# Filler matmuls on the tensor engine in the banded attention stage, with a zeroed operand and a shared PSUM destination

A Trainium2 kernel in raw Bass, reviewed for correctness before it was run.

## The reference

~~~python
import numpy as np
import jax
import jax.numpy as jnp
def _softmax(x, axis=-1):
    return jax.nn.softmax(x, axis=axis)
def _gelu(x):
    return jax.nn.gelu(x, approximate=True)
def _silu(x):
    return jax.nn.silu(x)
def _sigmoid(x):
    return jax.nn.sigmoid(x)
def _layernorm(x, axis=-1, eps=1e-05):
    m = jnp.mean(x, axis=axis, keepdims=True)
    v = jnp.var(x, axis=axis, keepdims=True)
    return (x - m) / jnp.sqrt(v + eps)
def _scatter_add(tgt, idx, src, axis=0):
    return tgt.at[idx].add(src)
def _segment_sum(src, seg, n):
    return jax.ops.segment_sum(src, seg, n)
kernel_name = 'mk_hybrid_d1_jaxref_r8_0e3858'
def setup_inputs(seed: int=0):
    np.random.seed(seed)
    _w = jnp.asarray
    def _L0_attn_a_setup():
        import jax, jax.numpy as jnp
        import numpy as np
        EMBED_DIM = 128
        NUM_HEADS = 16
        HEAD_DIM = EMBED_DIM // NUM_HEADS
        CHUNK_SIZE = 10
        LEFT_CONTEXT = 25
        RIGHT_CONTEXT = 0
        NEG_INF = -1e+30
        def chunk_attention_mask(seq_len: int) -> jnp.ndarray:
            i = jnp.arange(seq_len)[:, None]
            j = jnp.arange(seq_len)[None, :]
            chunk_start = i // CHUNK_SIZE * CHUNK_SIZE
            chunk_end = jnp.minimum(chunk_start + CHUNK_SIZE, seq_len)
            in_chunk = (j >= chunk_start) & (j < chunk_end)
            in_left = (j >= i - LEFT_CONTEXT) & (j < chunk_start)
            in_right = (j >= chunk_end) & (j < jnp.minimum(seq_len, i + RIGHT_CONTEXT + 1))
            allowed = in_chunk | in_left | in_right
            return jnp.where(allowed, 0.0, NEG_INF).astype(jnp.float32)
        key = jax.random.key(seed)
        ks = jax.random.split(key, 9)
        B, S, E = (2, 256, EMBED_DIM)
        s = 1.0 / np.sqrt(E)
        return {'hidden_states': jax.random.normal(ks[0], (B, S, E), jnp.float32), 'Wq': jax.random.normal(ks[1], (E, E), jnp.float32) * s, 'bq': jax.random.normal(ks[2], (E,), jnp.float32) * 0.02, 'Wk': jax.random.normal(ks[3], (E, E), jnp.float32) * s, 'bk': jax.random.normal(ks[4], (E,), jnp.float32) * 0.02, 'Wv': jax.random.normal(ks[5], (E, E), jnp.float32) * s, 'bv': jax.random.normal(ks[6], (E,), jnp.float32) * 0.02, 'Wo': jax.random.normal(ks[7], (E, E), jnp.float32) * s, 'bo': jax.random.normal(ks[8], (E,), jnp.float32) * 0.02}
    _L0_attn_a_in = _L0_attn_a_setup()
    def _L0_attn_b_setup():
        import jax, jax.numpy as jnp
        import numpy as np
        N_HEADS = 16
        key = jax.random.key(seed)
        ks = jax.random.split(key, 9)
        B, S, E = (2, 256, 128)
        s = 1.0 / np.sqrt(E)
        return {'x': jax.random.normal(ks[0], (B, S, E), jnp.float32), 'Wq': jax.random.normal(ks[1], (E, E), jnp.float32) * s, 'bq': jax.random.normal(ks[2], (E,), jnp.float32) * 0.01, 'Wk': jax.random.normal(ks[3], (E, E), jnp.float32) * s, 'bk': jax.random.normal(ks[4], (E,), jnp.float32) * 0.01, 'Wv': jax.random.normal(ks[5], (E, E), jnp.float32) * s, 'bv': jax.random.normal(ks[6], (E,), jnp.float32) * 0.01, 'Wo': jax.random.normal(ks[7], (E, E), jnp.float32) * s, 'bo': jax.random.normal(ks[8], (E,), jnp.float32) * 0.01}
    _L0_attn_b_in = _L0_attn_b_setup()
    def _L0_ffn_setup():
        import jax, jax.numpy as jnp
        import numpy as np
        N_EXPERTS = 32
        TOP_K = 8
        N_GROUP = 4
        TOPK_GROUP = 2
        ROUTED_SCALING = 2.5
        def _gate(x, gate_w, gate_bias):
            T, E = (x.shape[0], gate_w.shape[0])
            logits = jnp.einsum('th,eh->te', x, gate_w)
            scores = jax.nn.sigmoid(logits)
            scores_choice = scores + gate_bias[None, :]
            grp = scores_choice.reshape(T, N_GROUP, E // N_GROUP)
            top2, _ = jax.lax.top_k(grp, 2)
            group_scores = top2.sum(-1)
            _, grp_idx = jax.lax.top_k(group_scores, TOPK_GROUP)
            group_mask = jax.nn.one_hot(grp_idx, N_GROUP, dtype=scores.dtype).sum(1)
            expert_mask = jnp.repeat(group_mask, E // N_GROUP, axis=1)
            masked = jnp.where(expert_mask > 0, scores_choice, 0.0)
            _, topk_idx = jax.lax.top_k(masked, TOP_K)
            topk_w = jnp.take_along_axis(scores, topk_idx, axis=1)
            topk_w = topk_w / (topk_w.sum(-1, keepdims=True) + 1e-20)
            topk_w = topk_w * ROUTED_SCALING
            return (topk_idx, topk_w)
        def _mlp(x, wg, wu, wd):
            return jnp.einsum('...i,hi->...h', jax.nn.silu(jnp.einsum('...h,ih->...i', x, wg)) * jnp.einsum('...h,ih->...i', x, wu), wd)
        key = jax.random.key(seed)
        ks = jax.random.split(key, 9)
        B, S, H, I = (2, 64, 128, 64)
        w = 0.02
        return {'hidden_states': jax.random.normal(ks[0], (B, S, H), jnp.float32), 'gate_w': jax.random.normal(ks[1], (N_EXPERTS, H), jnp.float32) * w, 'gate_bias': jax.random.normal(ks[2], (N_EXPERTS,), jnp.float32) * w, 'expert_gate': jax.random.normal(ks[3], (N_EXPERTS, I, H), jnp.float32) * w, 'expert_up': jax.random.normal(ks[4], (N_EXPERTS, I, H), jnp.float32) * w, 'expert_down': jax.random.normal(ks[5], (N_EXPERTS, H, I), jnp.float32) * w, 'shared_gate': jax.random.normal(ks[6], (2 * I, H), jnp.float32) * w, 'shared_up': jax.random.normal(ks[7], (2 * I, H), jnp.float32) * w, 'shared_down': jax.random.normal(ks[8], (H, 2 * I), jnp.float32) * w}
    _L0_ffn_in = _L0_ffn_setup()
    _d = {'L0_attn_a_hidden_states': _L0_attn_a_in['hidden_states'], 'L0_attn_a_Wq': _L0_attn_a_in['Wq'], 'L0_attn_a_bq': _L0_attn_a_in['bq'], 'L0_attn_a_Wk': _L0_attn_a_in['Wk'], 'L0_attn_a_bk': _L0_attn_a_in['bk'], 'L0_attn_a_Wv': _L0_attn_a_in['Wv'], 'L0_attn_a_bv': _L0_attn_a_in['bv'], 'L0_attn_a_Wo': _L0_attn_a_in['Wo'], 'L0_attn_a_bo': _L0_attn_a_in['bo'], 'L0_attn_b_Wq': _L0_attn_b_in['Wq'], 'L0_attn_b_bq': _L0_attn_b_in['bq'], 'L0_attn_b_Wk': _L0_attn_b_in['Wk'], 'L0_attn_b_bk': _L0_attn_b_in['bk'], 'L0_attn_b_Wv': _L0_attn_b_in['Wv'], 'L0_attn_b_bv': _L0_attn_b_in['bv'], 'L0_attn_b_Wo': _L0_attn_b_in['Wo'], 'L0_attn_b_bo': _L0_attn_b_in['bo'], 'L0_ffn_gate_w': _L0_ffn_in['gate_w'], 'L0_ffn_gate_bias': _L0_ffn_in['gate_bias'], 'L0_ffn_expert_gate': _L0_ffn_in['expert_gate'], 'L0_ffn_expert_up': _L0_ffn_in['expert_up'], 'L0_ffn_expert_down': _L0_ffn_in['expert_down'], 'L0_ffn_shared_gate': _L0_ffn_in['shared_gate'], 'L0_ffn_shared_up': _L0_ffn_in['shared_up'], 'L0_ffn_shared_down': _L0_ffn_in['shared_down']}
    _x0 = _d['L0_attn_a_hidden_states']
    _d['L0_attn_a_hidden_states'] = jax.random.normal(jax.random.fold_in(jax.random.key(seed), 1), (4, 1024, 128), dtype=_x0.dtype)
    del _x0
    return _d
def reference(L0_attn_a_hidden_states, L0_attn_a_Wq, L0_attn_a_bq, L0_attn_a_Wk, L0_attn_a_bk, L0_attn_a_Wv, L0_attn_a_bv, L0_attn_a_Wo, L0_attn_a_bo, L0_attn_b_Wq, L0_attn_b_bq, L0_attn_b_Wk, L0_attn_b_bk, L0_attn_b_Wv, L0_attn_b_bv, L0_attn_b_Wo, L0_attn_b_bo, L0_ffn_gate_w, L0_ffn_gate_bias, L0_ffn_expert_gate, L0_ffn_expert_up, L0_ffn_expert_down, L0_ffn_shared_gate, L0_ffn_shared_up, L0_ffn_shared_down):
    def _L0_attn_a_ref(hidden_states, Wq, bq, Wk, bk, Wv, bv, Wo, bo):
        import jax, jax.numpy as jnp
        import numpy as np
        EMBED_DIM = 128
        NUM_HEADS = 16
        HEAD_DIM = EMBED_DIM // NUM_HEADS
        CHUNK_SIZE = 10
        LEFT_CONTEXT = 25
        RIGHT_CONTEXT = 0
        NEG_INF = -1e+30
        def chunk_attention_mask(seq_len: int) -> jnp.ndarray:
            i = jnp.arange(seq_len)[:, None]
            j = jnp.arange(seq_len)[None, :]
            chunk_start = i // CHUNK_SIZE * CHUNK_SIZE
            chunk_end = jnp.minimum(chunk_start + CHUNK_SIZE, seq_len)
            in_chunk = (j >= chunk_start) & (j < chunk_end)
            in_left = (j >= i - LEFT_CONTEXT) & (j < chunk_start)
            in_right = (j >= chunk_end) & (j < jnp.minimum(seq_len, i + RIGHT_CONTEXT + 1))
            allowed = in_chunk | in_left | in_right
            return jnp.where(allowed, 0.0, NEG_INF).astype(jnp.float32)
        B, S, E = hidden_states.shape
        H, D = (NUM_HEADS, HEAD_DIM)
        scaling = D ** (-0.5)
        def proj(x, W, b):
            y = jnp.einsum('bse,fe->bsf', x, W) + b
            return y.reshape(B, S, H, D).transpose(0, 2, 1, 3)
        q = proj(hidden_states, Wq, bq) * scaling
        k = proj(hidden_states, Wk, bk)
        v = proj(hidden_states, Wv, bv)
        scores = jnp.einsum('bhsd,bhtd->bhst', q, k)
        scores = scores + chunk_attention_mask(S)[None, None]
        probs = jax.nn.softmax(scores, axis=-1)
        out = jnp.einsum('bhst,bhtd->bhsd', probs, v)
        out = out.transpose(0, 2, 1, 3).reshape(B, S, E)
        out = jnp.einsum('bse,fe->bsf', out, Wo) + bo
        return out
    def _L0_attn_b_ref(x, Wq, bq, Wk, bk, Wv, bv, Wo, bo):
        import jax, jax.numpy as jnp
        import numpy as np
        N_HEADS = 16
        B, S, E = x.shape
        H = N_HEADS
        D = E // H
        q = (x @ Wq.T + bq).reshape(B, S, H, D)
        k = (x @ Wk.T + bk).reshape(B, S, H, D)
        v = (x @ Wv.T + bv).reshape(B, S, H, D)
        scores = jnp.einsum('bqnd,bknd->bnqk', q, k) / jnp.sqrt(jnp.float32(D))
        attn = jax.nn.softmax(scores, axis=1)
        out = jnp.einsum('bnqk,bknd->bnqd', attn, v)
        out = out.transpose(0, 2, 1, 3).reshape(B, S, E)
        return out @ Wo.T + bo
    def _L0_ffn_ref(hidden_states, gate_w, gate_bias, expert_gate, expert_up, expert_down, shared_gate, shared_up, shared_down):
        import jax, jax.numpy as jnp
        import numpy as np
        N_EXPERTS = 32
        TOP_K = 8
        N_GROUP = 4
        TOPK_GROUP = 2
        ROUTED_SCALING = 2.5
        def _gate(x, gate_w, gate_bias):
            T, E = (x.shape[0], gate_w.shape[0])
            logits = jnp.einsum('th,eh->te', x, gate_w)
            scores = jax.nn.sigmoid(logits)
            scores_choice = scores + gate_bias[None, :]
            grp = scores_choice.reshape(T, N_GROUP, E // N_GROUP)
            top2, _ = jax.lax.top_k(grp, 2)
            group_scores = top2.sum(-1)
            _, grp_idx = jax.lax.top_k(group_scores, TOPK_GROUP)
            group_mask = jax.nn.one_hot(grp_idx, N_GROUP, dtype=scores.dtype).sum(1)
            expert_mask = jnp.repeat(group_mask, E // N_GROUP, axis=1)
            masked = jnp.where(expert_mask > 0, scores_choice, 0.0)
            _, topk_idx = jax.lax.top_k(masked, TOP_K)
            topk_w = jnp.take_along_axis(scores, topk_idx, axis=1)
            topk_w = topk_w / (topk_w.sum(-1, keepdims=True) + 1e-20)
            topk_w = topk_w * ROUTED_SCALING
            return (topk_idx, topk_w)
        def _mlp(x, wg, wu, wd):
            return jnp.einsum('...i,hi->...h', jax.nn.silu(jnp.einsum('...h,ih->...i', x, wg)) * jnp.einsum('...h,ih->...i', x, wu), wd)
        orig_shape = hidden_states.shape
        H = orig_shape[-1]
        residuals = hidden_states
        x = hidden_states.reshape(-1, H)
        topk_idx, topk_w = _gate(x, gate_w, gate_bias)
        g = jnp.einsum('th,eih->eti', x, expert_gate)
        u = jnp.einsum('th,eih->eti', x, expert_up)
        outs = jnp.einsum('eti,ehi->eth', jax.nn.silu(g) * u, expert_down)
        outs_t = jnp.transpose(outs, (1, 0, 2))
        gathered = jnp.take_along_axis(outs_t, topk_idx[:, :, None], axis=1)
        final = (gathered * topk_w[:, :, None]).sum(1)
        shared = _mlp(residuals, shared_gate, shared_up, shared_down)
        return final.reshape(orig_shape) + shared
    x = L0_attn_a_hidden_states
    x = x + _L0_attn_a_ref(_layernorm(x, axis=-1), L0_attn_a_Wq, L0_attn_a_bq, L0_attn_a_Wk, L0_attn_a_bk, L0_attn_a_Wv, L0_attn_a_bv, L0_attn_a_Wo, L0_attn_a_bo)
    x = x + _L0_ffn_ref(_layernorm(x, axis=-1), L0_ffn_gate_w, L0_ffn_gate_bias, L0_ffn_expert_gate, L0_ffn_expert_up, L0_ffn_expert_down, L0_ffn_shared_gate, L0_ffn_shared_up, L0_ffn_shared_down)
    x = x + _L0_attn_b_ref(_layernorm(x, axis=-1), L0_attn_b_Wq, L0_attn_b_bq, L0_attn_b_Wk, L0_attn_b_bk, L0_attn_b_Wv, L0_attn_b_bv, L0_attn_b_Wo, L0_attn_b_bo)
    x = x + _L0_ffn_ref(_layernorm(x, axis=-1), L0_ffn_gate_w, L0_ffn_gate_bias, L0_ffn_expert_gate, L0_ffn_expert_up, L0_ffn_expert_down, L0_ffn_shared_gate, L0_ffn_shared_up, L0_ffn_shared_down)
    return x
_drawn_inputs = setup_inputs
def setup_inputs(seed=0):
    import zlib
    import numpy as np
    out = dict(_drawn_inputs(seed))
    spreads = {}
    factors = {'L0_attn_a_bq': 3.86,
     'L0_attn_a_bk': 64.0,
     'L0_attn_b_bq': 6.746,
     'L0_attn_b_bk': 6.889,
     'L0_attn_b_bo': 21.548,
     'L0_ffn_gate_w': 8.0,
     'L0_ffn_gate_bias': 8.0,
     'L0_ffn_expert_gate': 8.0,
     'L0_ffn_expert_up': 8.0,
     'L0_ffn_expert_down': 8.0,
     'L0_ffn_shared_gate': 7.723,
     'L0_ffn_shared_up': 7.866,
     'L0_ffn_shared_down': 7.821}
    for name, (base, spread) in spreads.items():
        noise = np.random.default_rng([zlib.crc32(name.encode()), seed]).standard_normal(out[name].shape)
        drawn = base * np.exp(spread * noise) if base else spread * noise
        out[name] = jnp.asarray(drawn.astype(out[name].dtype))
    for name, factor in factors.items():
        out[name] = (out[name] * factor).astype(out[name].dtype)
    return out
~~~

## The kernel before

This version passed the check below.

Parts that the change does not touch are left out, as marked.

~~~python
from contextlib import ExitStack
import numpy as np
import concourse.bass as bass
from concourse import mybir
F32 = mybir.dt.float32
F16 = mybir.dt.float16
BF16 = mybir.dt.bfloat16
ALU = mybir.AluOpType
ACT = mybir.ActivationFunctionType
AX = mybir.AxisListType
P = 128
B, S, E = 4, 1024, 128
T = B * S
NT = T // P
BT = S // P
NH, D = 16, 8
NG, GH = 4, 4
BLK = 512
NBLK = T // BLK
TB = BLK // P
SCALE = float(D) ** -0.5
EPS = 1e-5
CHUNK, LEFT = 10, 25
QT = 100
KW = QT + LEFT
NQT = -(-S // QT)
QPAD = NQT * QT
KPAD = QPAD + LEFT
HH = NH // 2
VA = D + 1
QS = 64
VSLOT = 32
NEXP, INTER = 32, 64
NPAIR = NEXP // 2
EGRP, EPG = 4, 8
TOPG = 2
ROUTED = 2.5
BIG = 1e30
WSCALE = 16.0
ASCALE = 4.0
NU = NPAIR + 1
ONE = 1
# ... lines 43 to 51 left out
class Mem:
# ... lines 53 to 58 left out
    def sb(self, name, shape, dt=F32):
        return self.ctx.enter_context(self.nc.sbuf_tensor(f"{self.stage}_{name}", shape, dt))
    def ps(self, name, shape, dt=F32):
        return self.ctx.enter_context(self.nc.psum_tensor(f"{self.stage}_{name}", shape, dt))
    def sem(self, name, by=None, credits=0):
        s = self.ctx.enter_context(self.nc.semaphore(f"{self.stage}_{name}"))
# ... lines 65 to 67 left out
    def start(self, eng, name):
        for s, by, credits in self.sems:
            if by == name:
                eng.sem_inc(s, ONE + credits)
def product(pe, out, w, i, hi, lo, start=True, stop=True):
    pe.matmul(out, w[:, i, 0, :], hi, start=start, stop=False)
    pe.matmul(out, w[:, i, 0, :], lo, start=False, stop=False)
# ... lines 75 to 115 left out
def layernorm_transposed(nc, stage, c, x, xnT, pad=0, scores=None):
    with Mem(nc, stage) as m:
# ... lines 118 to 131 left out
        def _(dve):
            m.start(dve, "dve")
            L = Chain(dve, chain).link
# ... lines 135 to 138 left out
                last = dve.bn_aggr(mv[:, t, :], stats[:, t, :])
            L(last)
            dve.tensor_scalar(std[:, :], mv[:, :, 1], EPS, None, ALU.add).then_inc(var_ready, 1)
            dve.wait_ge(std_ready, ONE + 1)
            L(dve.reciprocal(rstd[:, :], std[:, :]))
            def normalise(k, u):
                dve.wait_ge(turned_ready, ONE + k)
                for j in range(TB):
                    t = k * TB + j
                    last = dve.tensor_scalar(xn[:, u, j, :], tile_at(x, t), tile_at(mv, t)[:, 0:1], rstd[:, bass.ds(t, 1)], ALU.subtract, ALU.mult)
                last.then_inc(xn_ready, 1)
            def low_part(k, u):
                dve.wait_ge(high_ready, ONE + k + 1)
                at = bass.ds(k * BLK + pad, BLK)
                dve.tensor_tensor(xnT[:, 1, at], turned[:, u, :], xnT[:, 0, at],
                                  ALU.subtract).then_inc(low_ready, 1)
            def pair_of(k, last):
                for u in range(2):
                    if not (last and u == 1):
                        normalise(k + (u + 1), (u + 1) % 2)
                    low_part(k + u, u)
            normalise(0, 0)
            with dve.Fori(0, NBLK // 2 - 1) as pair:
                pair_of(pair * 2, False)
            pair_of(NBLK - 2, True)
        @block.tensor
        def _(pe):
            m.start(pe, "pe")
            def logits_of(k, u):
                pe.wait_ge(xs_ready, ONE + k + 2)
                pe.wait_ge(logits_read, ONE + k)
                for j in range(TB):
                    last = pe.matmul(logits[:, u, j * NEXP:(j + 1) * NEXP], xs[:, u, j * P:(j + 1) * P],
                                     c["gate_w"][:, :], start=(j == 0), stop=True, skip_group_check=True)
                last.then_inc(logits_ready, 1)
            def pair_of(k, first):
                for u in range(2):
                    pe.wait_ge(xn_ready, ONE + k + u + 1)
                    pe.wait_ge(low_ready, ONE + k + u)
                    for j in range(TB):
                        last = pe.transpose(turned[:, u, j * P:(j + 1) * P], xn[:, u, j, :], c["ident"][:, :])
                    last.then_inc(turned_ready, 1)
                    if scores is not None and not (first and u == 0):
                        logits_of(k + (u - 1), 1 - u)
            pair_of(0, True)
            with pe.Fori(1, NBLK // 2) as pair:
                pair_of(pair * 2, False)
            if scores is not None:
                logits_of(NBLK - 1, 1)
        @block.scalar
        def _(act):
            m.start(act, "act")
            act.wait_ge(var_ready, ONE + 1)
            act.activation(std[:, :], std[:, :], ACT.Sqrt).then_inc(std_ready, 1)
            if scores is not None:
                act.preload_act_table_set("sigmoid_and_others")
            def score_of(k, u):
                act.wait_ge(logits_ready, ONE + k + 1)
                act.activation(scores[:, bass.ds(k * TB, TB), :], logits[:, u, 0:TB * NEXP].rearrange("p (t e) -> p t e", t=TB),
                               ACT.Sigmoid).then_inc(logits_read, 1)
            def pair_of(k, first):
                for u in range(2):
                    act.wait_ge(turned_ready, ONE + k + u + 2)
                    if scores is not None:
                        act.activation(xs[:, u, :], turned[:, u, :], ACT.Copy).then_inc(xs_ready, 1)
                    act.activation(xnT[:, 0, bass.ds(k * BLK + (u * BLK + pad), BLK)], turned[:, u, :], ACT.Copy).then_inc(high_ready, 1)
                    if scores is not None and not (first and u == 0):
                        score_of(k + (u - 1), 1 - u)
            pair_of(0, True)
            with act.Fori(1, NBLK // 2) as pair:
                pair_of(pair * 2, False)
            if scores is not None:
                score_of(NBLK - 1, 1)
class Projections:
    UNITS = 2 * NG * (S // BLK)
    QUNITS = UNITS // 2
    RING = 4
    ON_ACT = 2
    def __init__(self, m, c, att, xnT, by_head, pads, hcols, gcols, banks):
        self.c, self.att, self.xnT, self.banks = c, att, xnT, banks
        self.pad, self.hpad, self.gpad = pads
        self.by_head = "qk".index(by_head)
        self.low_rows = [c["low_q"], c["low_k"]]
        self.high = m.sb("high", [P, self.RING, BLK], F16)
        self.parts = m.sb("parts", [P, 2, BLK], F16)
        self.HB = m.sb("HB", [P, NH, hcols], F16)
        self.GR = m.sb("GR", [P, NG, gcols], F16)
        self.proj_ready, self.high_ready = m.sem("proj_ready", "pe"), m.sem("high_ready", "act")
        self.parts_done, self.parts_ready, self.heads_done = m.sem("parts_done", "dve"), m.sem("parts_ready", "dve"), m.sem("heads_done", "act", 2)
    def unit(self, u):
        g, h = divmod(u // 2, S // BLK)
        return u % 2, g, h
    def clear_pads(self, pool, sem):
        n = 0
        for t, lo, hi in ((self.xnT, 0, self.pad), (self.xnT, self.pad + T, self.xnT.shape[2]), (self.HB, 0, self.hpad),
                          (self.HB, self.hpad + S, self.HB.shape[2]), (self.GR, 0, self.gpad), (self.GR, self.gpad + S, self.GR.shape[2])):
            if hi > lo:
                pool.memset(t[:, :, lo:hi], 0.0).then_inc(sem, 1)
                n += 1
        return n
    def on_pe(self, pe, b):
        for u in range(self.UNITS):
            kind, g, h = self.unit(u)
            at = bass.ds(b * S + (self.pad + h * BLK), BLK)
            bank = self.banks[u % self.RING]
            if u >= self.RING:
                pe.wait_ge(self.parts_done, ONE + b * self.UNITS + u - self.RING + 1)
            weight = (kind ^ self.by_head) * NG + g
            product(pe, bank, self.c[self.att + "parts"], weight, self.xnT[:, 0, at], self.xnT[:, 1, at], stop=False)
            pe.matmul(bank, self.c["bias_parts"][:, "ab".index(self.att[0]), weight, :], self.c["ones2"][:, :],
                      start=False, stop=True).then_inc(self.proj_ready, 1)
    def values_on_pe(self, pe, b, starts, rows, ready):
        w = self.c[self.att + "parts"]
        for i, start in enumerate(starts):
            bank, j = self.banks[i // TB], i % TB
            if j == 0:
                pe.wait_ge(self.parts_done, ONE + (b + 1) * self.UNITS - self.RING + i // TB + 1)
            at = bass.ds(b * S + start, rows)
            out = bank[0:rows, j * P:(j + 1) * P]
            pe.matmul(out, self.xnT[:, 0, at], w[:, 2 * NG, 0, :], start=(j == 0), stop=False, skip_group_check=True)
            pe.matmul(out, self.xnT[:, 0, at], w[:, 2 * NG, 1, :], start=False, stop=False, skip_group_check=True)
            last = pe.matmul(out, self.xnT[:, 1, at], w[:, 2 * NG, 0, :], start=False, stop=True, skip_group_check=True)
            if j == TB - 1 or i == len(starts) - 1:
                last.then_inc(ready, 1)
    def on_act(self, act, b):
        for u in range(self.UNITS):
            kind, g, h = self.unit(u)
            act.wait_ge(self.proj_ready, ONE + b * self.UNITS + u + 1)
            if u >= self.RING:
                act.wait_ge(self.parts_done, ONE + b * self.UNITS + u - self.RING + 1)
            act.activation(self.high[:, u % self.RING, :], self.banks[u % self.RING], ACT.Copy).then_inc(self.high_ready, 1)
            if kind == 1:
                act.wait_ge(self.parts_ready, ONE + b * self.QUNITS + u // 2 + 1)
                for n4 in range(self.ON_ACT):
                    last = act.activation(self.HB[:, GH * g + n4, self.hpad + h * BLK:self.hpad + (h + 1) * BLK], self.parts[:, u // 2 % 2, :],
                                          ACT.Copy, scale=self.c["head_rows"][:, n4:n4 + 1])
                last.then_inc(self.heads_done, 1)
    def on_dve(self, dve, b):
        for u in range(self.UNITS):
            kind, g, h = self.unit(u)
            high, whole = self.high[:, u % self.RING, :], self.banks[u % self.RING]
            dve.wait_ge(self.high_ready, ONE + b * self.UNITS + u + 1)
            if kind == 0:
                dve.wait_ge(self.parts_done, ONE + b * self.UNITS + u)
                dve.wait_ge(self.heads_done, ONE + b * self.QUNITS + u // 2)
                buf = u // 2 % 2
                ch = Chain(dve, self.parts_ready, b * self.QUNITS + u // 2)
                ch.link(dve.scalar_tensor_tensor(self.parts[:, buf, :], high, self.low_rows[self.by_head][:, 0:1], whole, ALU.mult, ALU.add))
                for n4 in range(self.ON_ACT, GH):
                    last = dve.tensor_scalar(self.HB[:, GH * g + n4, self.hpad + h * BLK:self.hpad + (h + 1) * BLK], self.parts[:, buf, :],
                                             self.c["head_rows"][:, n4:n4 + 1], None, ALU.mult)
            else:
                last = dve.scalar_tensor_tensor(self.GR[:, g, self.gpad + h * BLK:self.gpad + (h + 1) * BLK],
                                                high, self.low_rows[1 - self.by_head][:, 0:1], whole, ALU.mult, ALU.add)
            last.then_inc(self.parts_done, 1)
def project_out(pe, c, att, out, attT, n):
    for j in range(TB):
        o = out[:, j * P:(j + 1) * P]
        pe.matmul(o, attT[:, (n * TB + j) * P:(n * TB + j + 1) * P], c[att + "WoT"][:, :], start=(j == 0), stop=False, skip_group_check=True)
        last = pe.matmul(o, c["ones"][0:1, :], c[att + "bo"][0:1, :], start=False, stop=True, skip_group_check=True)
    return last
def banded_attention(nc, c, x, xnT):
    NSTEP = 2 * NQT
    FRONT = NSTEP + 1
    NVG = -(-NQT // TB)
    with Mem(nc, "band") as m:
        score = m.ps("score", [P, 2, 2, BLK])
        turned = m.ps("turned", [P, 2, BLK])
        outp = m.ps("outp", [P, BLK])
        outT = m.ps("outT", [P, BLK])
        pr = Projections(m, c, "a_", xnT, "k", (LEFT, LEFT, 0), KPAD + QT, QPAD + QT, [score[:, u // 2, u % 2, :] for u in range(4)])
        vw = m.sb("vw", [P, NQT * NH, VA])
        shift = m.sb("shift", [P, 2, HH], BF16)
        prob = m.sb("prob", [P, 2, HH, KW])
        probT = m.sb("probT", [P, 2, HH, QT])
        rden = m.sb("rden", [P, NH])
        on = m.sb("on", [P, NH, D])
        attT = m.sb("attT", [P, QPAD])
        cleared, v_ready, v_done = m.sem("cleared", "pool"), m.sem("v_ready", "pe"), m.sem("v_done", "dve")
        score_ready, shift_ready, shifted = m.sem("score_ready", "pe"), m.sem("shift_ready", "dve"), m.sem("shifted", "pe")
        prob_ready, turned_ready = m.sem("prob_ready", "act"), m.sem("turned_ready", "pe", 1)
        probT_ready, half_done = m.sem("probT_ready", "dve"), m.sem("half_done", "pe", 1)
        on_ready, onT_ready, attT_ready = m.sem("on_ready", "dve"), m.sem("onT_ready", "pe"), m.sem("attT_ready", "act")
        proj_ready, added, chain, passed = m.sem("proj_o_ready", "pe"), m.sem("added", "dve"), m.sem("chain", "dve"), m.sem("pe_passed")
        block = m.ctx.enter_context(nc.Block())
        NCLEAR = 6
        @block.gpsimd
        def _(pool):
            m.start(pool, "pool")
            n = pr.clear_pads(pool, cleared)
            pool.memset(vw[:, :, D:VA], 1.0).then_inc(cleared, 1)
            assert n + 1 == NCLEAR
        @block.tensor
        def _(pe):
            m.start(pe, "pe")
            pe.wait_ge(cleared, ONE + NCLEAR)
            def scores_of(t, h):
                for k in range(2):
                    g = 2 * h + k
                    pe.matmul(score[0:QT, h, k, 0:GH * KW].rearrange("p (a w) -> p a w", a=GH), pr.GR[:, g, bass.ds(t * QT, QT)],
                              pr.HB[:, g * GH:(g + 1) * GH, bass.ds(t * QT, KW)], start=True, stop=False, skip_group_check=True)
                for k in range(2):
                    last = pe.matmul(score[0:QT, h, k, 0:GH * KW].rearrange("p (a w) -> p a w", a=GH), c["identb"][0:QT, 0:QT],
                                     tile_at(c["band"], t)[0:QT, :][:, None, :].broadcast_to([QT, GH, KW]),
                                     start=False, stop=False, skip_group_check=True)
                last.then_inc(score_ready, 1)
            def take_maximum(b, t, h):
                pe.wait_ge(shift_ready, ONE + b * FRONT + t * 2 + (h + 1))
                for k in range(2):
                    last = pe.matmul(score[0:QT, h, k, 0:GH * KW].rearrange("p (a w) -> p a w", a=GH), c["identb"][0:QT, 0:QT],
                                     shift[0:QT, h, k * GH:(k + 1) * GH][:, :, None].broadcast_to([QT, GH, KW]),
                                     start=False, stop=True, skip_group_check=True)
                last.then_inc(shifted, 1)
            def turn(step, h):
                pe.wait_ge(prob_ready, ONE + step + 1)
                pe.wait_ge(probT_ready, ONE + step)
                for j in range(HH):
                    last = pe.transpose(turned[0:KW, j // GH, (j % GH) * QT:(j % GH + 1) * QT],
                                        prob[0:QT, h, j, :], c["ident"][0:QT, 0:QT])
                last.then_inc(turned_ready, 1)
            def attend(step, tile, t, h):
                pe.wait_ge(probT_ready, ONE + step + 1)
                if h == 0:
                    pe.wait_ge(on_ready, ONE + tile)
                for j in range(HH):
                    n = HH * h + j
                    last = pe.matmul(outp[0:QT, n * VA:(n + 1) * VA], probT[0:KW, h, j, :], tile_at(vw, t * NH + n)[0:KW, :],
                                     start=(n == 0), stop=True, skip_group_check=True)
                last.then_inc(half_done, 1)
            def turn_output(tile):
                pe.wait_ge(on_ready, ONE + tile + 1)
                pe.wait_ge(attT_ready, ONE + tile)
                pe.transpose(outT[:, 0:QT], on[0:QT, :, :].rearrange("p n d -> p (n d)"),
                             c["ident"][0:QT, 0:QT]).then_inc(onT_ready, 1)
            def tile_of(b, t, first):
                step, tile = b * NSTEP + t * 2, b * NQT + t
                pe.wait_ge(prob_ready, ONE + step)
                scores_of(t, 1)
                take_maximum(b, t, 0)
                if not first:
                    turn(step - 1, 1)
                    attend(step - 2, tile - 1, t - 1, 0)
                pe.wait_ge(prob_ready, ONE + step + 1)
                scores_of(t + 1, 0)
                take_maximum(b, t, 1)
                turn(step, 0)
                if not first:
                    attend(step - 1, tile - 1, t - 1, 1)
                    turn_output(tile - 1)
            with pe.Fori(0, B) as b:
                pe.wait_ge(shift_ready, ONE + b * FRONT)
                pr.on_pe(pe, b)
                pr.values_on_pe(pe, b, [w * QT for w in range(NQT)], KW, v_ready)
                pe.wait_ge(pr.parts_done, ONE + (b + 1) * pr.UNITS)
                pe.wait_ge(pr.heads_done, ONE + (b + 1) * pr.QUNITS + 2)
                pe.wait_ge(v_done, ONE + (b + 1) * NVG)
                pe.wait_ge(added, ONE + b * 2)
                scores_of(0, 0)
                tile_of(b, 0, True)
                with pe.Fori(1, NQT) as t:
                    tile_of(b, t, False)
                end, last_tile = (b + 1) * NSTEP, (b + 1) * NQT - 1
                turn(end - 1, 1)
                attend(end - 2, last_tile, NQT - 1, 0)
                attend(end - 1, last_tile, NQT - 1, 1)
                turn_output(last_tile)
                pe.wait_ge(attT_ready, ONE + (b + 1) * NQT)
                for n, o in enumerate((outp, outT)):
                    project_out(pe, c, "a_", o, attT, n).then_inc(proj_ready, 1)
        @block.scalar
        def _(act):
            m.start(act, "act")
            def exponentials(step, h):
                act.wait_ge(shifted, ONE + step + 1)
                act.wait_ge(turned_ready, ONE + step)
                act.activation(prob[0:QT, h, :, :].rearrange("p (k a) w -> p k (a w)", k=2),
                               score[0:QT, h, :, 0:GH * KW], ACT.Exp, scale=SCALE / ASCALE ** 2).then_inc(prob_ready, 1)
            def copy_output(tile, t):
                act.wait_ge(onT_ready, ONE + tile + 1)
                act.activation(attT[:, bass.ds(t * QT, QT)], outT[:, 0:QT], ACT.Copy).then_inc(attT_ready, 1)
            with act.Fori(0, B) as b:
                pr.on_act(act, b)
                for h in range(2):
                    exponentials(b * NSTEP + h, h)
                act.wait_ge(proj_ready, ONE + b * 2)
                with act.Fori(1, NQT) as t:
                    for h in range(2):
                        exponentials(b * NSTEP + t * 2 + h, h)
                    copy_output(b * NQT + t - 1, t - 1)
                copy_output((b + 1) * NQT - 1, NQT - 1)
        @block.vector
        def _(dve):
            m.start(dve, "dve")
            def largest(b, front, h):
                dve.wait_ge(score_ready, ONE + front + 1)
                dve.wait_ge(shift_ready, ONE + front)
                dve.tensor_reduce(shift[0:QT, h, :].rearrange("p (k a) -> p k a", k=2),
                                  score[0:QT, h, :, 0:GH * KW].rearrange("p k (a w) -> p k a w", a=GH),
                                  AX.X, ALU.max, negate=True).then_inc(shift_ready, 1)
            def copy_turned(step, h):
                dve.wait_ge(turned_ready, ONE + step + 2)
                dve.wait_ge(half_done, ONE + step)
                dve.tensor_copy(probT[0:KW, h, :, :].rearrange("p (k a) q -> p k (a q)", k=2),
                                turned[0:KW, :, 0:GH * QT]).then_inc(probT_ready, 1)
            def divide(tile):
                dve.wait_ge(half_done, ONE + 2 * tile + 3)
                dve.wait_ge(on_ready, ONE + tile)
                o = outp[0:QT, 0:NH * VA].rearrange("p (n v) -> p n v", v=VA)
                ch = Chain(dve, chain, tile)
                ch.link(dve.reciprocal(rden[0:QT, :], o[:, :, D]))
                dve.wait_ge(onT_ready, ONE + tile)
                dve.tensor_tensor(on[0:QT, :, :], o[:, :, 0:D], rden[0:QT, :][:, :, None].broadcast_to([QT, NH, D]),
                                  ALU.mult).then_inc(on_ready, 1)
            def tile_of(b, t, first):
                step, tile, front = b * NSTEP + t * 2, b * NQT + t, b * FRONT + t * 2
                largest(b, front + 1, 1)
                if not first:
                    copy_turned(step - 1, 1)
                largest(b, front + 2, 0)
                copy_turned(step, 0)
                if not first:
                    divide(tile - 1)
            with dve.Fori(0, B) as b:
                dve.wait_ge(onT_ready, ONE + b * NQT)
                pr.on_dve(dve, b)
                for g in range(NVG):
                    n = min(TB, NQT - g * TB)
                    dve.wait_ge(v_ready, ONE + b * NVG + g + 1)
                    for j in range(n):
                        w = g * TB + j
                        last = dve.scalar_tensor_tensor(
                            vw[0:KW, w * NH:(w + 1) * NH, 0:D], pr.banks[g][0:KW, j * E:(j + 1) * E].rearrange("p (n d) -> p n d", n=NH),
                            1 / ASCALE, c["a_bv"][0:KW, :].rearrange("p (n d) -> p n d", n=NH), ALU.mult, ALU.add)
                    last.then_inc(v_done, 1)
                largest(b, b * FRONT, 0)
                tile_of(b, 0, True)
                with dve.Fori(1, NQT) as t:
                    tile_of(b, t, False)
                copy_turned((b + 1) * NSTEP - 1, 1)
                divide((b + 1) * NQT - 1)
                for n, o in enumerate((outp, outT)):
                    dve.wait_ge(proj_ready, ONE + b * 2 + n + 1)
                    xt = x[:, bass.ds(b * BT + n * TB, TB), :]
                    dve.tensor_tensor(xt, xt, o[:, :].rearrange("p (t e) -> p t e", t=TB), ALU.add).then_inc(added, 1)
def head_softmax_attention(nc, c, x, xnT):
    NQ = S // P
    UB = NQ * BT
    FRONT = 2 * UB + 1
    NVG = BT // TB
    LAG, RING = 2, 4
    ON_DVE = 14
    with Mem(nc, "head") as m:
        score = m.ps("score", [P, 2, 2, BLK])
        den = m.ps("den", [P, 2, BLK])
        outp = m.ps("outp", [P, BLK])
        spare = m.ps("spare", [P, BLK])
        pr = Projections(m, c, "b_", xnT, "q", (0, 0, 0), S + P, S, [score[:, u // 2, u % 2, :] for u in range(4)])
        vs = m.sb("vs", [P, BT, (NH + 1) * VSLOT])
        shift = m.sb("shift", [P, 2, QS], BF16)
        ex = m.sb("ex", [P, RING, NH, P])
        half = m.sb("half", [P, 2, NH // 2, P])
        recip = m.sb("recip", [P, 2, P])
        lnd = m.sb("lnd", [P, P])
        outT = m.sb("outT", [P, S])
        cleared, v_ready, v_done = m.sem("cleared", "pool"), m.sem("v_ready", "pe"), m.sem("v_done", "dve")
        score_ready, shift_ready, shifted = m.sem("score_ready", "pe"), m.sem("shift_ready", "dve"), m.sem("shifted", "pe")
        ex_ready, den_ready = m.sem("ex_ready", "act"), m.sem("den_ready", "pe", 1)
        quarter_ready, rest_ready = m.sem("quarter_ready", "pool"), m.sem("rest_ready", "pool", 1)
        recip_ready, prob_ready = m.sem("recip_ready", "act", 1), m.sem("prob_ready", "dve", 1)
        av_done, outT_ready = m.sem("av_done", "pe", RING - 1), m.sem("outT_ready", "act")
        proj_ready, added = m.sem("proj_o_ready", "pe"), m.sem("added", "dve")
        vs_cleared = m.sem("vs_cleared", "dve")
        act_chain, pool_chain = m.sem("act_chain", "act"), m.sem("pool_chain", "pool")
        block = m.ctx.enter_context(nc.Block())
        NCLEAR = 1
        @block.gpsimd
        def _(pool):
            m.start(pool, "pool")
            n = pr.clear_pads(pool, cleared)
            assert n == NCLEAR
            def sum_heads(unit, kt):
                e, hf = ex[:, kt % RING, :, :], half[:, kt % 2, :, :]
                ch = Chain(pool, pool_chain, unit)
                pool.wait_ge(ex_ready, ONE + 2 * unit + 2)
                pool.wait_ge(den_ready, ONE + unit)
                ch.link(pool.tensor_tensor(hf, e[:, 0:8, :], e[:, 8:16, :], ALU.add))
                pool.tensor_tensor(hf[:, 0:4, :], hf[:, 0:4, :], hf[:, 4:8, :], ALU.add).then_inc(quarter_ready, 1)
            def weigh_rest(unit, kt):
                pool.wait_ge(recip_ready, ONE + unit + 2)
                e = ex[:, kt % RING, ON_DVE:, :]
                pool.tensor_tensor(e, e, recip[:, kt % 2, :][:, None, :].broadcast_to([P, NH - ON_DVE, P]),
                                   ALU.mult).then_inc(rest_ready, 1)
            def chunk_of(b, q, first):
                for kt in range(BT):
                    unit = b * UB + q * BT + kt
                    sum_heads(unit, kt)
                    if not (first and kt < LAG):
                        weigh_rest(unit - LAG, (kt - LAG) % BT)
            with pool.Fori(0, B) as b:
                chunk_of(b, 0, True)
                with pool.Fori(1, NQ) as q:
                    chunk_of(b, q, False)
                for kt in range(BT - LAG, BT):
                    weigh_rest(b * UB + (UB - BT + kt), kt)
        @block.tensor
        def _(pe):
            m.start(pe, "pe")
            pe.wait_ge(cleared, ONE + NCLEAR)
            def scores_of(q, s):
                kt, h = divmod(s % (2 * BT), 2)
                cols = q * P + (s // (2 * BT)) * P + h * QS
                for g in range(NG):
                    last = pe.matmul(score[:, s % 2, g // 2, (g % 2) * GH * QS:(g % 2 + 1) * GH * QS].rearrange("p (a w) -> p a w", a=GH),
                                     pr.GR[:, g, kt * P:(kt + 1) * P], pr.HB[:, g * GH:(g + 1) * GH, bass.ds(cols, QS)],
                                     start=(g % 2 == 0), stop=False, skip_group_check=True)
                last.then_inc(score_ready, 1)
            def attend(unit, chunk, kt):
# ... lines 556 to 559 left out
                for n in range(NH):
                    g, n4 = divmod(n, GH)
                    at = n * VSLOT + VSLOT - D - n4 * D
                    last = pe.matmul(outp[g * 32:(g + 1) * 32, 0:P], vs[:, kt, at:at + 32], ex[:, kt % RING, n, :],
                                     start=(kt == 0 and n4 == 0), stop=(kt == BT - 1 and n4 == GH - 1), skip_group_check=True)
                last.then_inc(av_done, 1)
            def denominator_of(unit, kt):
# ... lines 567 to 571 left out
            def chunk_of(b, q, first):
                for s in range(2 * BT):
# ... lines 574 to 578 left out
                    for k in range(2):
                        last = pe.matmul(score[:, s % 2, k, :].rearrange("p (a w) -> p a w", a=NH // 2), c["identb"][:, :],
                                         shift[:, s % 2, :][:, None, :].broadcast_to([P, NH // 2, QS]),
                                         start=False, stop=True, skip_group_check=True)
                    last.then_inc(shifted, 1)
                    if s % 2 == 0 and not (first and kt < LAG):
# ... lines 585 to 588 left out
            with pe.Fori(0, B) as b:
# ... lines 590 to 596 left out
                scores_of(0, 0)
                chunk_of(b, 0, True)
                with pe.Fori(1, NQ) as q:
                    chunk_of(b, q, False)
# ... lines 601 to 605 left out
                for n, o in enumerate((outp, spare)):
                    project_out(pe, c, "b_", o, outT, n).then_inc(proj_ready, 1)
        @block.scalar
        def _(act):
# ... lines 610 to 618 left out
            def copy_out(chunk, col):
                act.wait_ge(av_done, ONE + chunk * BT + BT + RING - 1)
                act.activation(outT[:, col], outp[:, 0:P], ACT.Copy).then_inc(outT_ready, 1)
            def chunk_of(b, q, first):
                for kt in range(BT):
# ... lines 624 to 636 left out
            with act.Fori(0, B) as b:
                pr.on_act(act, b)
                act.wait_ge(proj_ready, ONE + b * 2)
                chunk_of(b, 0, True)
                with act.Fori(1, NQ) as q:
                    chunk_of(b, q, False)
# ... lines 643 to 648 left out
        def _(dve):
# ... lines 650 to 652 left out
            def largest(front, s):
                dve.wait_ge(score_ready, ONE + front + 1)
                dve.wait_ge(shift_ready, ONE + front)
                dve.tensor_reduce(shift[:, s % 2, :], score[:, s % 2, :, :].rearrange("p k (a w) -> p w k a", a=NH // 2),
                                  AX.XY, ALU.max, negate=True).then_inc(shift_ready, 1)
            def weigh(unit, kt):
                dve.wait_ge(recip_ready, ONE + unit + 2)
# ... lines 660 to 667 left out
            with dve.Fori(0, B) as b:
# ... lines 669 to 678 left out
                largest(b * FRONT, 0)
                chunk_of(b, 0, True)
                with dve.Fori(1, NQ) as q:
                    chunk_of(b, q, False)
# ... lines 683 to 688 left out
def route(nc, stage, c, sc, wT):
    with Mem(nc, stage) as m:
# ... lines 691 to 702 left out
        def _(dve):
            m.start(dve, "dve")
            L = Chain(dve, chain).link
# ... lines 706 to 756 left out
        def _(pe):
            m.start(pe, "pe")
            pe.wait_ge(w3_ready, ONE + 1)
            with pe.Fori(0, NBLK // 2) as pair:
                k = pair * 2
                for u in range(2):
                    pe.wait_ge(pt_read, ONE + k + u)
                    for j in range(TB):
                        last = pe.matmul(pt[0:3 * NEXP, u, j * P:(j + 1) * P], tile_at(w3, k * TB + (u * TB + j)), c["identb"][:, :],
                                         start=(j == 0), stop=True, skip_group_check=True)
                    last.then_inc(pt_ready, 1)
        @block.scalar
# ... lines 769 to 775 left out
def experts(nc, stage, c, x, xnT, wT):
    UNITS = 2 * NU
    with Mem(nc, stage) as m:
# ... lines 779 to 789 left out
        def _(pe):
            m.start(pe, "pe")
            def gate_and_up(k, unit, g):
# ... lines 793 to 797 left out
                if i < NPAIR:
                    last = pe.matmul(wide[:, g % 2, :], c["pair_rows"][0:3 * NEXP, i, :], wT[0:3 * NEXP, at], start=True, stop=True)
                last.then_inc(up_ready, 1)
            def down_of(k, unit, g):
# ... lines 802 to 881 left out
SHAPES = {
    "ident": ([P, P], F32), "identb": ([P, P], BF16), "ones": ([1, P], F32), "ones2": ([2, BLK], F16), "bias_rows": ([2, 1], F32),
    "band": ([QT, NQT + 1, KW], BF16), "pair_rows": ([3 * NEXP, NPAIR, P], BF16),
    "low_q": ([P, 1], F32), "low_k": ([P, 1], F32), "head_rows": ([P, GH], F32), "lower": ([P, EGRP * EGRP], F32),
# ... lines 886 to 889 left out
WEIGHTS = {
# ... lines 891 to 896 left out
ROWS = ("gate_bias", "a_bv", "b_bv")
def build(nc, drams, x_dram, out):
    with ExitStack() as ctx:
        c = {n: ctx.enter_context(nc.sbuf_tensor(f"c_{n}", s, dt)) for n, (s, dt) in SHAPES.items()}
        x = ctx.enter_context(nc.sbuf_tensor("x_tokens", [P, NT, E], F32))
# ... lines 902 to 905 left out
        for n in WEIGHTS:
            c[n] = ctx.enter_context(nc.sbuf_tensor(f"c_{n}", [P, WEIGHTS[n][0], 2, P], F16))
        c["bias_parts"] = ctx.enter_context(nc.sbuf_tensor("c_bias_parts", [2, 2, 2 * NG, P], F16))
# ... lines 909 to 928 left out
def constants(bf16):
    k = {}
    k["ident"] = np.eye(P, dtype=np.float32)
    k["identb"] = np.eye(P, dtype=np.float32).astype(bf16)
    k["ones"] = np.ones((1, P), np.float32)
    k["ones2"] = np.ones((2, BLK), np.float16)
# ... lines 935 to 962 left out
def kernel(**inputs):
# ... lines 964 to 988 left out
    for n in d:
        v = np.ascontiguousarray(d[n])
        arrays["in_" + n] = v
        drams[n] = nc.dram_tensor("in_" + n, v.shape, mybir.dt.from_np(v.dtype), kind="ExternalInput").ap()
    arrays["in_x"] = x
    x_dram = nc.dram_tensor("in_x", x.shape, F32, kind="ExternalInput").ap()
    out = nc.dram_tensor("out_x", x.shape, F32, kind="ExternalOutput").ap()
# ... lines 996 to 999 left out
~~~

## The change

The tensor engine idles in the banded attention loop while it waits for the vector engine's maxima and for the scalar engine's exponentials, and such gaps can drop its clock. The change fills them with small bf16 matmuls of `identb` against a zeroed tile `warm`, three before each maximum is applied and five before each probability transpose. Their output goes to `outT[:, 2 * P:]`, columns that the output transpose does not use, and nobody reads it. The gpsimd engine zeroes `warm` under the existing `cleared` semaphore, whose count goes from 6 to 7.

~~~diff
--- before.py
+++ after.py
@@ -300,8 +300,9 @@
 def banded_attention(nc, c, x, xnT):
     NSTEP = 2 * NQT
     FRONT = NSTEP + 1
     NVG = -(-NQT // TB)
+    WAIT_SHIFT, WAIT_PROB = 3, 5
     with Mem(nc, "band") as m:
         score = m.ps("score", [P, 2, 2, BLK])
         turned = m.ps("turned", [P, 2, BLK])
         outp = m.ps("outp", [P, BLK])
@@ -313,22 +314,24 @@
         probT = m.sb("probT", [P, 2, HH, QT])
         rden = m.sb("rden", [P, NH])
         on = m.sb("on", [P, NH, D])
         attT = m.sb("attT", [P, QPAD])
+        warm = m.sb("warm", [P, 2 * P], BF16)
         cleared, v_ready, v_done = m.sem("cleared", "pool"), m.sem("v_ready", "pe"), m.sem("v_done", "dve")
         score_ready, shift_ready, shifted = m.sem("score_ready", "pe"), m.sem("shift_ready", "dve"), m.sem("shifted", "pe")
         prob_ready, turned_ready = m.sem("prob_ready", "act"), m.sem("turned_ready", "pe", 1)
         probT_ready, half_done = m.sem("probT_ready", "dve"), m.sem("half_done", "pe", 1)
         on_ready, onT_ready, attT_ready = m.sem("on_ready", "dve"), m.sem("onT_ready", "pe"), m.sem("attT_ready", "act")
         proj_ready, added, chain, passed = m.sem("proj_o_ready", "pe"), m.sem("added", "dve"), m.sem("chain", "dve"), m.sem("pe_passed")
         block = m.ctx.enter_context(nc.Block())
-        NCLEAR = 6
+        NCLEAR = 7
         @block.gpsimd
         def _(pool):
             m.start(pool, "pool")
             n = pr.clear_pads(pool, cleared)
             pool.memset(vw[:, :, D:VA], 1.0).then_inc(cleared, 1)
-            assert n + 1 == NCLEAR
+            pool.memset(warm[:, :], 0.0).then_inc(cleared, 1)
+            assert n + 2 == NCLEAR
         @block.tensor
         def _(pe):
             m.start(pe, "pe")
             pe.wait_ge(cleared, ONE + NCLEAR)
@@ -341,16 +344,21 @@
                     last = pe.matmul(score[0:QT, h, k, 0:GH * KW].rearrange("p (a w) -> p a w", a=GH), c["identb"][0:QT, 0:QT],
                                      tile_at(c["band"], t)[0:QT, :][:, None, :].broadcast_to([QT, GH, KW]),
                                      start=False, stop=False, skip_group_check=True)
                 last.then_inc(score_ready, 1)
+            def keep_clock(n):
+                for _ in range(n):
+                    pe.matmul(outT[:, 2 * P:], c["identb"][:, :], warm[:, :], start=True, stop=True, skip_group_check=True)
             def take_maximum(b, t, h):
+                keep_clock(WAIT_SHIFT)
                 pe.wait_ge(shift_ready, ONE + b * FRONT + t * 2 + (h + 1))
                 for k in range(2):
                     last = pe.matmul(score[0:QT, h, k, 0:GH * KW].rearrange("p (a w) -> p a w", a=GH), c["identb"][0:QT, 0:QT],
                                      shift[0:QT, h, k * GH:(k + 1) * GH][:, :, None].broadcast_to([QT, GH, KW]),
                                      start=False, stop=True, skip_group_check=True)
                 last.then_inc(shifted, 1)
             def turn(step, h):
+                keep_clock(WAIT_PROB)
                 pe.wait_ge(prob_ready, ONE + step + 1)
                 pe.wait_ge(probT_ready, ONE + step)
                 for j in range(HH):
                     last = pe.transpose(turned[0:KW, j // GH, (j % GH) * QT:(j % GH + 1) * QT],
~~~

## The check

The check is the build for the chip, then a run in the instruction-level simulator with its race detector on. The run must end, and the outputs must be finite and agree with the reference within bounds. The ways it can end:

A. it passes
B. a data race: two accesses to the same memory (SBUF, PSUM or DRAM) that nothing orders, a PSUM bank conflict among them
C. a semaphore race: a wait that different increments can meet, or an increment or clear that is not ordered with a wait and can change what the wait sees
D. deadlock or hang: instructions wait on each other for ever, whether the build finds the cycle, the simulator stops, or the run times out
E. NaN or inf turns up in an output or on the way
F. wrong values: finite, but they differ from the reference by more than the check allows
G. a read of memory that was never written or still holds another tile's data, or an access out of bounds
H. the build refuses the kernel: no space, an operand or instruction that the hardware rules do not allow, or a check of the builder such as low-precision accumulation
I. the chip stops the program with an error

## The review, before the run

**PSUM bank of `outT` (highest risk).** The stage uses all eight banks: `score` 4, `turned` 2, `outp` 1, `outT` 1. No bank is free for filler output, so `keep_clock` shares the `outT` bank. Its writes cover columns 256 to 511 on all 128 partitions.

The other users of that bank are these:
- PE `turn_output` writes `outT[:, 0:QT]`.
- ACT `copy_output` reads `outT[:, 0:QT]`.
- PE `project_out` writes the bank, and DVE reads it for the residual add.

For `turn_output` and `copy_output` the bytes are disjoint from the fillers'. The Trainium skill's PSUM page, however, says two engines must be kept apart by bank and 32-partition quadrant, even at disjoint columns. The question is therefore whether each filler is ordered against the ACT copy.

**PE against ACT, trip by trip.** NQT is 11 and NSTEP is 22. ACT trip t runs `exponentials` 2t and 2t+1, then `copy_output` of tile t-1. PE `tile_of` t ends with `turn_output(tile - 1)`, which releases that copy.

Take batch 0 and PE trip t=2, step 4. Its first wait is `pe.wait_ge(prob_ready, ONE + step)`, so exponentials 0 to 3 are done. `copy_output(0, 0)` follows exponential 3 in ACT order, so this wait does not cover it.

PE then runs `scores_of(2, 1)` and `keep_clock(WAIT_SHIFT)`. After that come the `shift_ready` wait and `turn(3, 1)`, which begins with `keep_clock(WAIT_PROB)`. `shift_ready` comes from DVE reductions that depend on score matmuls and never on the copy.

The first PE wait that implies the copy is `pe.wait_ge(prob_ready, ONE + step + 1)`, which needs exponential 4. The explicit `pe.wait_ge(attT_ready, ONE + tile)` in `turn_output` comes later still. Eight filler matmuls per trip, for t=2 to 10, are unordered with an ACT read of the same bank.

**End of batch.** This is the tightest spot. `tile_of(b, 10)` ends with the transpose that increments `onT_ready`. The next PE code is `turn(end - 1, 1)`, whose first action is `keep_clock(WAIT_PROB)`, with no wait in between. ACT wakes on that increment and reads the bank while five 256-column matmuls stream into it. In the loop, four 500-column score matmuls may hide the overlap in time, but here nothing separates the two.

The old code was safe because every PE write to this bank stood behind `attT_ready` or `added`.

**DVE reads of `outT`.** Safe. PE waits `added, ONE + b * 2` before `scores_of(0, 0)`, so the previous batch's two adds are finished before any new filler. The last ACT copy is closed by `attT_ready, ONE + (b + 1) * NQT` before `project_out`.

**Accumulation bits.** Safe. A filler with `start=True` clears the bank's bits but not its data. No group is open in `outT` when fillers run. `project_out` begins with `start=(j == 0)`, and no filler falls inside it.

**`cleared`.** Safe. `clear_pads` gives 5: two for xnT, two for HB, one for GR. With `vw` and `warm` that makes 7, matching `NCLEAR = 7`, and PE waits for all of it. `warm` is written once and never changed.

**Shapes and space.** `identb` is [128,128] bf16 and `warm` is [128,256] bf16. The output is 256 fp32 columns within one bank. `warm` costs 512 bytes per partition, which looks small beside the visible tiles.

**Deadlock and semaphore counts.** Fillers neither wait nor increment, so no other count or wait threshold changes.

**Numerics.** Fillers write zeros to columns that `project_out` overwrites before anyone reads them. The result should be unchanged if the accesses do not collide.

**Least trust:** `keep_clock` inside `turn` and `take_maximum`, against `copy_output`. The open doubt is whether the detector treats disjoint columns of one bank as a conflict. The visible waits of the old code keep engines apart by whole bank, so they give no evidence that sharing is tolerated.

A 0.13, B 0.80, C 0.01, D 0.01, E 0.01, F 0.01, G 0.01, H 0.01, I 0.01.

Forecast: B

## The result

The version failed with a data race.

~~~text
PsumBankConflict: PSUM bank conflict (core 0): PE WRITE(band_outT) and the earlier Activation READ(band_outT) both use PSUM bank 7, partitions 0-31, and nothing orders them: the earlier instruction is Activation instruction #64 and engine PE is only synchronized with Activation instructions through #63. Two engines may not access one 2048-byte PSUM bank within the same 32-partition quadrant at the same time, reads included and whether or not their bytes overlap (here partitions 0-127 on Activation and 0-127 on PE): the bank is one single-ported RAM per partition and the hardware does not arbitrate. On trn2 the NEFF runs to completion and NRT reports TRAINIUM_NC_ERROR_TYPE_PSUM_COLLISION (NRT_EXEC_COMPLETED_WITH_ERR, code 1004), a colliding read can return corrupted data and a colliding Activation or DVE write is mostly dropped; measured for every pairing of a PE write, an Activation read or write and a DVE read or write in one block, clean across quadrants and across banks. Order the two with a semaphore wait, or put them on different banks. (neuron-cc's scheduler fences such pairs, in a pass concourse does not run; Tile serializes the accesses to each PSUM bank.)
Prior Instruction I-1464 : ACT Activation out=[dt.float32@band_attT_set:R[Activation_tmp_1462][[1100, 128], [1, 100]]] in=[dt.float32@band_outT_set:[[512, 128], [1, 100]], 0, 1, 0] func=ActivationFunctionType.Copy  update:S[band_attT_ready]++1
Current Instruction I-971 :  PE Matmult out=[dt.float32@band_outT_set+256:[[512, 128], [1, 256]]] in=[dt.bfloat16@band_warm_set:[[256, 128], [1, 256]], dt.bfloat16@c_identb_set:[[128, 128], [1, 128]]] start_tensor_calc=True stop_tensor_calc=True tile_size=(128, 128) tile_position=(0, 0) 
~~~

## The repair

A later version passed the same check. Against the failing version:

~~~diff
--- before.py
+++ after.py
@@ -295,19 +295,19 @@
     for j in range(TB):
         o = out[:, j * P:(j + 1) * P]
         pe.matmul(o, attT[:, (n * TB + j) * P:(n * TB + j + 1) * P], c[att + "WoT"][:, :], start=(j == 0), stop=False, skip_group_check=True)
         last = pe.matmul(o, c["ones"][0:1, :], c[att + "bo"][0:1, :], start=False, stop=True, skip_group_check=True)
     return last
 def banded_attention(nc, c, x, xnT):
     NSTEP = 2 * NQT
     FRONT = NSTEP + 1
     NVG = -(-NQT // TB)
-    WAIT_SHIFT, WAIT_PROB = 3, 5
+    WAIT_PROB = 5
     with Mem(nc, "band") as m:
         score = m.ps("score", [P, 2, 2, BLK])
         turned = m.ps("turned", [P, 2, BLK])
         outp = m.ps("outp", [P, BLK])
         outT = m.ps("outT", [P, BLK])
         pr = Projections(m, c, "a_", xnT, "k", (LEFT, LEFT, 0), KPAD + QT, QPAD + QT, [score[:, u // 2, u % 2, :] for u in range(4)])
         vw = m.sb("vw", [P, NQT * NH, VA])
         shift = m.sb("shift", [P, 2, HH], BF16)
         prob = m.sb("prob", [P, 2, HH, KW])
@@ -341,31 +341,30 @@
                     pe.matmul(score[0:QT, h, k, 0:GH * KW].rearrange("p (a w) -> p a w", a=GH), pr.GR[:, g, bass.ds(t * QT, QT)],
                               pr.HB[:, g * GH:(g + 1) * GH, bass.ds(t * QT, KW)], start=True, stop=False, skip_group_check=True)
                 for k in range(2):
                     last = pe.matmul(score[0:QT, h, k, 0:GH * KW].rearrange("p (a w) -> p a w", a=GH), c["identb"][0:QT, 0:QT],
                                      tile_at(c["band"], t)[0:QT, :][:, None, :].broadcast_to([QT, GH, KW]),
                                      start=False, stop=False, skip_group_check=True)
                 last.then_inc(score_ready, 1)
             def keep_clock(n):
                 for _ in range(n):
-                    pe.matmul(outT[:, 2 * P:], c["identb"][:, :], warm[:, :], start=True, stop=True, skip_group_check=True)
+                    pe.matmul(turned[:, 0, 0:2 * P], c["identb"][:, :], warm[:, :], start=True, stop=True, skip_group_check=True)
             def take_maximum(b, t, h):
-                keep_clock(WAIT_SHIFT)
                 pe.wait_ge(shift_ready, ONE + b * FRONT + t * 2 + (h + 1))
                 for k in range(2):
                     last = pe.matmul(score[0:QT, h, k, 0:GH * KW].rearrange("p (a w) -> p a w", a=GH), c["identb"][0:QT, 0:QT],
                                      shift[0:QT, h, k * GH:(k + 1) * GH][:, :, None].broadcast_to([QT, GH, KW]),
                                      start=False, stop=True, skip_group_check=True)
                 last.then_inc(shifted, 1)
             def turn(step, h):
+                pe.wait_ge(probT_ready, ONE + step)
                 keep_clock(WAIT_PROB)
                 pe.wait_ge(prob_ready, ONE + step + 1)
-                pe.wait_ge(probT_ready, ONE + step)
                 for j in range(HH):
                     last = pe.transpose(turned[0:KW, j // GH, (j % GH) * QT:(j % GH + 1) * QT],
                                         prob[0:QT, h, j, :], c["ident"][0:QT, 0:QT])
                 last.then_inc(turned_ready, 1)
             def attend(step, tile, t, h):
                 pe.wait_ge(probT_ready, ONE + step + 1)
                 if h == 0:
                     pe.wait_ge(on_ready, ONE + tile)
                 for j in range(HH):
~~~

## Which parts matter

Each of these was run through the same check:

- only the part of the repair at lines 350 to 352 (from `pe.matmul(outT[:, 2 * P:], c["identb"][:, :], warm[:, :], start=True, `) of the failing version: failed with a data race ("PsumBankConflict: PSUM bank conflict (core 0): DVE READ(band_turned) and the earlier PE WRITE(band_turned) both use PSUM bank 4, partitions 0-31, and nothing orders them: the earlier instruction is PE instruction #168 and engine DVE is only synchronized with PE instructions through #158. Two engines may not access one 2048-byte PSUM bank within the same 32-partition quadrant at the same time, reads included and whether or not their bytes overlap (here partitions 0-127 on PE and 0-124 on DVE): the bank is one single-ported RAM per partition and the hardwa")
- only the part of the repair at lines 360 to 362 (from `keep_clock(WAIT_PROB)`) of the failing version: failed with a data race, as before
- the repair without its part at lines 304 to 304 (from `WAIT_SHIFT, WAIT_PROB = 3, 5`) of the failing version: passed the check
- the repair without its part at lines 360 to 362 (from `keep_clock(WAIT_PROB)`) of the failing version: failed with a data race ("PsumBankConflict: PSUM bank conflict (core 0): DVE READ(band_turned) and the earlier PE WRITE(band_turned) both use PSUM bank 4, partitions 0-31, and nothing orders them: the earlier instruction is PE instruction #168 and engine DVE is only synchronized with PE instructions through #158. Two engines may not access one 2048-byte PSUM bank within the same 32-partition quadrant at the same time, reads included and whether or not their bytes overlap (here partitions 0-127 on PE and 0-124 on DVE): the bank is one single-ported RAM per partition and the hardwa")

## Why

The fault is that `keep_clock` writes a PSUM bank which the scalar engine may still be reading. The line `pe.matmul(outT[:, 2 * P:], c["identb"][:, :], warm[:, :], ...)` writes columns 256 to 511 of `outT` on all 128 partitions. `copy_output` on ACT reads columns 0 to 99 of the same bank. The bytes are disjoint, but the rule goes by bank and 32-partition quadrant.

The ordering fails as follows, for a loop trip t of 2 or more.

1. At the end of PE trip t-1, `turn_output(tile - 1)` transposes tile t-2 into `outT` and increments `onT_ready`.
2. ACT trip t-1 runs exponentials 2t-2 and 2t-1, and then `copy_output` of tile t-2.
3. PE trip t starts with `pe.wait_ge(prob_ready, ONE + step)`, where step is 2t plus the batch offset. That wait covers exponential 2t-1 and stops one activation short of the copy.
4. PE then issues three fillers in `take_maximum(b, t, 0)` and five in `turn(step - 1, 1)`. No wait reached up to the end of those fillers implies the copy; the `shift_ready` wait comes from DVE reductions of score matmuls.
5. The copy is first implied by `pe.wait_ge(prob_ready, ONE + step + 1)`, which follows those eight fillers.

The message has this shape: the copy is Activation instruction #64, and PE is synchronized through #63. If #63 is the exponential just before the copy, the flagged filler lies in the loop. At the end of the batch, the fillers of `turn(end - 1, 1)` also run while the copy of tile NQT-2 is unordered. There PE would be synchronized only through the first exponential of that ACT trip. The output does not name the loop trip or which `keep_clock` call issued I-971.

The part at lines 350 to 352 moves the fillers to `turned[:, 0, 0:2 * P]` and drops the call in `take_maximum`. The part at lines 360 to 362 moves `pe.wait_ge(probT_ready, ONE + step)` ahead of the fillers in `turn`. The runs show that both are needed.

- With only lines 360 to 362, the check failed as before.
- With only lines 350 to 352, it failed with a DVE read of `band_turned` against a PE write in bank 4. The fillers then ran before the wait that says DVE has copied the previous step out of `turned`.
- Without line 304, the repair passed. That line only removes the unused constant `WAIT_SHIFT`.

The pair is a cure. ACT never reads `turned`. The `probT_ready` wait puts every earlier `copy_turned` before the fillers. The next read waits for `turned_ready`, which the last transpose increments after the fillers in PE order. The transposes overwrite the zeros in the region that DVE reads.

Lines 350 to 352 were run as one part, so no run separates the new destination from the dropped call. By the code the drop is needed too. Fillers in `take_maximum(b, t, 1)` would follow `turn(step - 1, 1)` with nothing ordering them after `copy_turned(step - 1, 1)` (not run). No run shows whether the fillers keep the clock up.

## On a chip

It can do harm: the Trainium skill's page on PSUM reports a TensorE write against a ScalarE read in one bank and quadrant raising the collision error (status 1004), disjoint columns included, with the reader mostly getting wrong data. Here wrong data would land in `attT`. That needs the two accesses to overlap in time, which no run above shows for this kernel.

## The review in hindsight

The review forecast B and was right. The deciding step was to follow PE's first wait of the trip, `pe.wait_ge(prob_ready, ONE + step)`, into ACT's program order and see that `copy_output` comes after the exponential it covers. It also applied the bank and quadrant rule instead of stopping at disjoint columns.

One point is of emphasis and not an error. The review called the end of the batch "the tightest spot". That pair is indeed unordered by the code, but the message has PE synchronized through the instruction directly before the copy, which fits the loop trips better. Its remark that the score matmuls "may hide the overlap in time" had no bearing on the verdict, because the tool objected that nothing orders the two accesses.

## What to carry to other kernels

When a change adds writes to unused columns of a PSUM bank, treat them as accesses to the whole bank. For each one, find the wait that puts it after the other engines' last access and the wait that puts their next access after it, even if nobody reads the result. A wait on a compute producer covers that engine's compute instructions only up to the increment, so check whether the reader comes before or after it. Moving such writes to another bank brings in that bank's readers; here the move, run with the `take_maximum` call dropped, failed alone and passed together with the `probT_ready` wait placed before the fillers.
